# A change to a kernel

A Trainium2 kernel in raw Bass. Each change is traced through the code before it is run; then its result is given, and at the end why.

## The inputs

From the reference program:

~~~python
kernel_name = 'mk_macaron_d1_jaxref_r8_542a7a'
_drawn_inputs = setup_inputs
def setup_inputs(seed: int=0):
    np.random.seed(seed)
    _w = jnp.asarray
    def _L0_attn_setup():
        import jax, jax.numpy as jnp
        import numpy as np
        B, L, D, H = (4, 128, 128, 16)
        HD = D // H
        MAX_LEN = 128
        SCALE = HD ** 0.5
        def _rel_idx(seq_len):
            r = jnp.arange(seq_len)
            dist = r[None, :] - r[:, None]
            return jnp.clip(dist, -MAX_LEN, MAX_LEN) + MAX_LEN
        key = jax.random.key(seed)
        ks = jax.random.split(key, 7)
        sd = 1.0 / np.sqrt(D)
        x = jax.random.normal(ks[0], (B, L, D), dtype=jnp.float32)
        Wq = jax.random.normal(ks[1], (D, D), dtype=jnp.float32) * sd
        Wk = jax.random.normal(ks[2], (D, D), dtype=jnp.float32) * sd
        Wv = jax.random.normal(ks[3], (D, D), dtype=jnp.float32) * sd
        Wo = jax.random.normal(ks[4], (D, D), dtype=jnp.float32) * sd
        pek = jax.random.normal(ks[5], (2 * MAX_LEN + 1, HD), dtype=jnp.float32) / np.sqrt(HD)
        pev = jax.random.normal(ks[6], (2 * MAX_LEN + 1, HD), dtype=jnp.float32) / np.sqrt(HD)
        return {'x': x, 'Wq': Wq, 'Wk': Wk, 'Wv': Wv, 'Wo': Wo, 'pek': pek, 'pev': pev}
    _L0_attn_in = _L0_attn_setup()
    def _L0_ffn_setup():
        import jax, jax.numpy as jnp
        import numpy as np
        B, S, D = (4, 512, 128)
        DD = 4 * D
        N_EXPERTS = 8
        CAPACITY = 1.0
        LN_EPS = 1e-05
        key = jax.random.key(seed)
        ks = jax.random.split(key, 8)
        s1 = 1.0 / np.sqrt(D)
        s2 = 1.0 / np.sqrt(DD)
        return {'x': jax.random.normal(ks[0], (B, S, D), jnp.float32), 'gate_w': jax.random.normal(ks[1], (N_EXPERTS, D), jnp.float32) * 0.02, 'ln_w': jnp.ones((D,), jnp.float32), 'ln_b': jnp.zeros((D,), jnp.float32), 'fc1s': jax.random.normal(ks[2], (N_EXPERTS, DD, D), jnp.float32) * s1, 'b1s': jax.random.normal(ks[3], (N_EXPERTS, DD), jnp.float32) * s1, 'fc2s': jax.random.normal(ks[4], (N_EXPERTS, D, DD), jnp.float32) * s2, 'b2s': jax.random.normal(ks[5], (N_EXPERTS, D), jnp.float32) * s2}
    _L0_ffn_in = _L0_ffn_setup()
    _d = {'L0_attn_x': _L0_attn_in['x'], 'L0_attn_Wq': _L0_attn_in['Wq'], 'L0_attn_Wk': _L0_attn_in['Wk'], 'L0_attn_Wv': _L0_attn_in['Wv'], 'L0_attn_Wo': _L0_attn_in['Wo'], 'L0_attn_pek': _L0_attn_in['pek'], 'L0_attn_pev': _L0_attn_in['pev'], 'L0_ffn_gate_w': _L0_ffn_in['gate_w'], 'L0_ffn_ln_w': _L0_ffn_in['ln_w'], 'L0_ffn_ln_b': _L0_ffn_in['ln_b'], 'L0_ffn_fc1s': _L0_ffn_in['fc1s'], 'L0_ffn_b1s': _L0_ffn_in['b1s'], 'L0_ffn_fc2s': _L0_ffn_in['fc2s'], 'L0_ffn_b2s': _L0_ffn_in['b2s']}
    _x0 = _d['L0_attn_x']
    _d['L0_attn_x'] = jax.random.normal(jax.random.fold_in(jax.random.key(seed), 1), (16, 256, 128), dtype=_x0.dtype)
    del _x0
    return _d
def setup_inputs(seed=0):
    import zlib
    import numpy as np
    out = dict(_drawn_inputs(seed))
    spreads = {'L0_ffn_ln_w': (1.0, 0.6), 'L0_ffn_ln_b': (0.0, 0.8)}
    factors = {'L0_ffn_b1s': 8.0, 'L0_ffn_b2s': 8.0}
    for name, (base, spread) in spreads.items():
        noise = np.random.default_rng([zlib.crc32(name.encode()), seed]).standard_normal(out[name].shape)
        drawn = base * np.exp(spread * noise) if base else spread * noise
        out[name] = jnp.asarray(drawn.astype(out[name].dtype))
    for name, factor in factors.items():
        out[name] = (out[name] * factor).astype(out[name].dtype)
    return out
~~~

## The kernel

This version passes the check below. Parts that the changes do not touch are left out, as marked.

~~~python
from contextlib import ExitStack
import concourse.bass as bass
from concourse import mybir
F32 = mybir.dt.float32
BF16 = mybir.dt.bfloat16
I32 = mybir.dt.int32
U32 = mybir.dt.uint32
ALU = mybir.AluOpType
ACT = mybir.ActivationFunctionType
AX = mybir.AxisListType
P = 128
class Tally:
    def __init__(self, sem):
        self.sem, self.n, self.base = sem, 0, 0
# ... lines 15 to 20 left out
def macaron_block(nc, x, wq, wk, wv, wo, pek, pev, gate_w, ln_w, ln_b, fc1s, b1s, fc2s, b2s, out):
    NB, L, D = x.shape
    E, FF, _ = fc1s.shape
# ... lines 24 to 35 left out
    with ctx:
        def sem(name):
            return ctx.enter_context(nc.semaphore(name))
        ARENA = 52000
        arena = ctx.enter_context(nc.sbuf_tensor("arena", [P, ARENA], F32))
        psum = ctx.enter_context(nc.psum_tensor("banks", [P, 8, 512], F32))
        taken = [0]
        H, HD = 16, D // 16
        NP = NB // 2
# ... lines 45 to 52 left out
        assert L == 2 * P and H * HD == D and TERMS * 2 * HD <= 96
        def place(words, at=None):
            at = taken[0] if at is None else at
            taken[0] = max(taken[0], at + words)
            assert taken[0] <= ARENA, taken[0]
            return arena[:, at:at + words], at
        ident, _ = place(P)
        ones_bf = place(P // 2)[0].bitcast(BF16)
# ... lines 61 to 106 left out
        mask_bf, gt_bf, eq_bf, sel_bf = (place(P)[0].bitcast(BF16).rearrange("p (h n) -> p h n", h=2)
                                         for _ in range(4))
        scan, place_t = (place(2 * P)[0].rearrange("p (h n) -> p h n", h=2) for _ in range(2))
        pos_i, lo_i, hi_i = (place(ET)[0].bitcast(I32) for _ in range(3))
        lo_bf, hi_bf = (place(ET // 2)[0].bitcast(BF16) for _ in range(2))
        neg_mean = place(NT)[0]
        idx_p, _ = place(E * HI)
        idx_i = place(E * HI)[0].bitcast(I32)
        idx = place(E * NJ)[0].bitcast(U32)
        eqhi = place(ET * HI // 2)[0].bitcast(BF16).rearrange("p (b n) -> p b n", b=HI)
        taken[0] = PHASE
        probs, at_probs = place(3 * 2 * H * P)
        probs = probs.rearrange("p (k n q) -> p k n q", k=3, n=2 * H)
        q_st, at_q = place(2 * H * PT // 2)
        q_st = q_st.bitcast(BF16).rearrange("p (r h c n) -> p r h c n", r=2, h=H, c=2)
        k_st, at_k = place(2 * H * PT // 2)
        k_st = k_st.bitcast(BF16).rearrange("p (r h n) -> p r h n", r=2, h=H)
# ... lines 124 to 133 stand in the diff
        own_q = place(4)[0]
        lane_i, lane_f = place(1)[0].bitcast(I32), place(1)[0]
        sums = place(4 * P)[0].rearrange("p (c n) -> p c n", c=4)
        assert taken[0] <= ARENA
        q_words = arena[:, at_q:at_q + H * PT].rearrange("p (h c n) -> p h c n", c=2, n=PT // 4)
        k_words = arena[:, at_k:at_k + H * PT].rearrange("p (h n) -> p h n", n=PT // 2)
        an = place(NT * D, at_probs)[0].rearrange("p (t d) -> p t d", d=D)
        anT = place(NT * D, at_probs + NT * D)[0]
        part = place(4 * 3 * 256, at_probs + 2 * NT * D)[0].bitcast(BF16).rearrange("p (r w n) -> p r w n", r=4, w=3)
        rest = place(2 * 512, at_probs + 2 * NT * D + 3072)[0].rearrange("p (r n) -> p r n", r=2)
        QT = TOK // 4
        quarter = [place(4 * QT, at_q + 4 * QT * b)[0].rearrange("p (w n) -> p w n", w=4) for b in (0, 2, 1, 3)]
        o_all, o_inv, o_rel, o_nat = ([a[:, w] for a in quarter] for w in range(4))
        def by_et(a):
            return a.rearrange("p (e t) -> p e t", e=E)
        table = [nc.dram_tensor(f"table{n}", [TOK, GW], F32).ap() for n in range(2)]
        x_mid = nc.dram_tensor("x_mid", [TOK, D], F32).ap()
        out_rows = out.rearrange("b l d -> (b l) d")
        total = [x_mid, out_rows]
        qs = nc.dram_tensor("query_parts", [3, HD, H, TOK], BF16).ap()
        ks = nc.dram_tensor("key_parts", [3, HD, H, TOK], BF16).ap()
        pv_ext = nc.dram_tensor("rel_v_extended", [PW, HD], F32).ap()
        o_dram = nc.dram_tensor("head_outputs", [H, 32, TOK], F32).ap()
        o_rows = o_dram.rearrange("(g j) d n -> (j d) g n", j=4)
        inv_dram = nc.dram_tensor("inverse_sums", [H, TOK], F32).ap()
        r_dram = nc.dram_tensor("relative_outputs", [P, H, 2 * P], F32).ap()
# ... lines 160 to 186 left out
        s_yT = sem("yT_ready")
        s_h, s_g = sem("fc1_ready"), sem("gelu_ready")
        s_o, s_os = sem("fc2_ready"), sem("out_scaled")
        s_sc = sem("scattered")
        s_back = sem("x_reloaded")
        s_ffn = sem("experts_done")
        s_pe1 = sem("rel_v_extended_stored")
        s_rk = sem("rel_k_rows_loaded")
        s_rv = sem("rel_v_loaded")
        s_ext = sem("rel_k_parts_ready")
        s_an, s_anT = sem("attention_input_ready"), sem("attention_input_transposed")
        s_pj, s_p1, s_p1r = sem("projection_ready"), sem("first_part_ready"), sem("rest_ready")
        s_p2, s_part, s_pst = sem("second_part_ready"), sem("parts_ready"), [sem(f"parts_stored{i}") for i in range(4)]
        s_vp, s_vr = sem("values_projected"), sem("values_read")
        s_parity = sem("parity_rows_ready")
        s_zero = sem("attention_buffers_cleared")
        s_load = [sem(f"pair_loaded{i}") for i in range(2)]
# ... lines 204 to 211 stand in the diff
        s_ost = [sem(f"head_outputs_stored{i}") for i in range(2)]
        s_rst = sem("relative_outputs_stored")
        s_sum, s_inv, s_invst = sem("sums_loaded"), sem("sums_inverted"), sem("inverse_sums_stored")
        s_all = [sem(f"head_outputs_loaded{c}") for c in range(4)]
        s_rel = [sem(f"relative_outputs_loaded{c}") for c in range(4)]
        s_turned = sem("relative_outputs_in_token_order")
        s_nat = sem("outputs_normalised")
        s_wo, s_wor = sem("output_projected"), sem("output_added")
        block = ctx.enter_context(nc.Block())
        TR = (0, 1)
        B_GATE, B_CNT, B_IDX = 2, 3, 3
        H_B, O_B = (4, 5), (6, 7)
        NWB = 2 * E
        NXB = NT // 4
        NAB = NWB + NXB
        NYB = E
        TRN = NWB + NXB + NYB
# ... lines 229 to 231 left out
        def in_pairs(engine, pair):
            pair(0, 0, 0)
            with engine.Fori(0, NP // 2 - 1) as i:
                pair(2 * i + 1, 1, i)
                pair(2 * i + 2, 0, i + 1)
            pair(NP - 1, 1, NP // 2 - 1)
# ... lines 238 to 240 left out
        SLOTS = [(0, 0, False), (0, 2, False), (1, 0, False), (1, 2, False)] + \
                [(b, q, True) for b in range(2) for q in range(4, 8)]
        NS = len(SLOTS)
# ... lines 244 to 247 left out
        def chunks(pr, i):
            return 8 * pr - 4 + (TAIL.index(i) if isinstance(pr, int) and pr == NP else i)
# ... lines 250 to 253 left out
        T_BANK, O_BANK = 6, 7
        WO_BANK = (4, 5)
        TAIL_BANK = (O_BANK, 0, 2, 3, 1)
        def stacked(pr, r):
            for a, b in RUNS:
                for c in range(2):
                    lanes = slice((TERMS * c + a) * HD, (TERMS * c + b) * HD)
                    q = qs[Q_PART[a], 0:HD, :, bass.ds(pr * PT + c * L, L)]
                    q = q.unsqueeze(0).to_broadcast([b - a, HD, H, L])
# ... lines 263 to 279 left out
        def load_inverses(engine, c):
            src = bass.AP(inv_dram.tensor, c * QT, [[TOK, H], [0, HD], [1, QT]])
# ... lines 282 to 284 left out
        def tr_bank(k):
            return psum[:, TR[k % 2], :]
        @block.sync
        def _(sp):
            xr = x.rearrange("b l d -> (b l) d").rearrange("(t p) d -> p t d", p=P)
            for c in range(4):
                sp.dma_start(x_sb[:, 8 * c:8 * c + 8, :], xr[:, 8 * c:8 * c + 8, :]).then_inc(s_x[c], 16)
            sp.dma_start(logit[0:E, 0:D], gate_w).then_inc(s_par, 16)
            sp.dma_start(logit[0:E * NC, D:2 * D], b1s.rearrange("e (c p) -> (e c) p", p=P)).then_inc(s_par, 16)
            sp.dma_start(lnw, ln_w.unsqueeze(1)).then_inc(s_par, 16)
            sp.dma_start(lnb, ln_b.unsqueeze(1)).then_inc(s_par, 16)
            for i, w in enumerate((wq, wk, wv, wo)):
                sp.dma_start(hT[:, 0, i, 0:D], w).then_inc(s_par, 16)
            sp.dma_start(hT[:, 1, 0, 0:2 * HD].rearrange("p (t d) -> p t d", t=2),
                         pek[0:2 * P, :].rearrange("(t p) d -> p t d", p=P)).then_inc(s_par, 16)
            sp.dma_start(b2_all, b2s.unsqueeze(0).to_broadcast([P, E, D])).then_inc(s_b2, 16)
            sp.dma_start(pv_ext[0:P - 1, :], pev[0:1, :].to_broadcast([P - 1, HD])).then_inc(s_pe1, 16)
            sp.dma_start(pv_ext[P - 1:3 * P - 1, :], pev[0:2 * P, :]).then_inc(s_pe1, 16)
            def expert_layer(n):
                if n:
                    sp.wait_ge(s_wor, NT // 4)
                for h in range(2):
                    es = slice(4 * h, 4 * h + 4)
                    sp.dma_start(raw1[:, es], fc1s[es].rearrange("e (c p) d -> p e c d", p=P)).then_inc(s_raw, 16)
                    sp.dma_start(raw2[:, es], fc2s[es].rearrange("e d f -> d e f")).then_inc(s_raw, 16)
                sp.wait_ge(s_init, n + 1)
                sp.dma_start(total[n].rearrange("(t p) d -> p t d", p=P), x_sb).then_inc(s_acc, 16)
                sp.wait_ge(s_z, 2 * n + 2)
                sp.dma_start(table[n].rearrange("(t p) g -> p t g", p=P), zt).then_inc(s_tab, 16)
                sp.wait_ge(s_idxi, n + 1)
                for r in range(4):
                    sp.dma_start(idx[32 * r:32 * r + 32, :],
                                 idx_i[0:32, 32 * r:32 * r + 32].bitcast(U32)).then_inc(s_idxd, 16)
            sp.wait_ge(s_ext, 1)
            sp.wait_ge(s_const, 9)
            for t in range(TERMS):
                for c in range(2):
                    r = (TERMS * c + t) * HD
                    sp.dma_start(rel_k[r:r + HD, 0:PW - 2], ext_part[:, K_PART[t], 1 - c:PW - 1 - c]).then_inc(s_rk, 16)
            def attention():
                sp.wait_ge(s_ffn, 1)
                xm = x_mid.rearrange("(t p) d -> p t d", p=P)
                for c in range(4):
                    sp.dma_start(x_sb[:, 8 * c:8 * c + 8, :], xm[:, 8 * c:8 * c + 8, :]).then_inc(s_x[c], 16)
                sp.wait_ge(s_pe1, 32)
                sp.dma_start(rel_v, bass.AP(pv_ext.tensor, 0, [[HD, P], [1, 2 * P * HD]])).then_inc(s_rv, 16)
                loads = list(stacked(0, 0))
                for i in range(2 * NP):
                    sp.wait_ge(s_part, i + 1)
                    dst = (qs if i % 2 == 0 else ks)[:, :, :, PT * (i // 2):PT * (i // 2) + PT]
                    sp.dma_start(dst.rearrange("w d h n -> (d h) w n"), part[:, i % 4]).then_inc(s_pst[i % 4], 16)
                    if i == 4:
                        for b in range(2):
# ... lines 338 to 350 stand in the diff
                sp.wait_ge(s_rst, 16 * (NP + 1))
                load_relative(sp, 3)
            expert_layer(0)
            attention()
            expert_layer(1)
        @block.gpsimd
        def _(pool):
            def step(i):
                s_pool.inc(i)
                pool.wait_ge(s_pool.sem, s_pool.now())
            step(pool.memset(ident, 0.0))
            pool.affine_select(out=ident, in_=ident, compare_op=ALU.not_equal, fill=1.0, base=0,
                               pattern=[[-1, P]], channel_multiplier=1).then_inc(s_const, 1)
            step(pool.memset(same_bf, 0.0))
            for b in range(4):
                last = pool.memset(same_bf[32 * b:32 * b + 32, 32 * b:32 * b + 32], 1.0)
            last.then_inc(s_const, 1)
# ... lines 368 to 370 left out
            pool.memset(ones_bf, 1.0).then_inc(s_const, 1)
# ... lines 372 to 387 left out
            def expert_layer(n):
# ... lines 389 to 395 left out
                pool.tensor_tensor(hot_hi[:, 0], eqhi, tile_bf.unsqueeze(1).to_broadcast([P, HI, ET]),
# ... lines 397 to 414 left out
                AHEAD = 5
                for e in range(AHEAD):
                    gather(e)
                pool.wait_ge(s_acc, 16 * (n + 1))
                for e in range(E):
                    scatter(e)
                    if e + AHEAD < E:
                        gather(e + AHEAD)
                    elif n == 0 and e < E - 1:
                        q, i = 2 * H // 4, e - (E - AHEAD)
                        pool.memset(k_words[96:P, q * i:q * i + q], 0.0).then_inc(s_zero, 1)
                        pool.wait_ge(s_zero, i + 2)
                pool.wait_ge(s_sc, 64 * (n + 1) * E)
                pool.nop().then_inc(s_ffn, 1)
            def settled(semaphore, value):
                reach(pool, semaphore, value)
                pool.wait_ge(s_const, 9)
# ... lines 432 to 438 stand in the diff
                                       ALU.subtract).then_inc(s_part, 1)
                for i in range(2 * NP):
                    third_part(i)
                def pair(pr, r, k):
                    first, last = isinstance(pr, int) and pr == 0, isinstance(pr, int) and pr == NP - 1
                    if first:
                        pool.wait_ge(s_vr, NT // 4)
                    if not first:
                        settled(s_chunk, 8 * pr - 7)
                    pool.tensor_copy(v_pair[:, r], v_all[:, bass.ds(pr * 4, 4)]).then_inc(s_vpair, 1)
                    if first:
                        for i in range(4):
                            pool.wait_ge(s_pst[i], 16 * (NP // 2))
                    loads = [] if last else list(stacked(pr + 1, 1 - r))
                    if loads:
                        settled(s_score, NS * pr)
                    def load_some(n):
# ... lines 456 to 466 left out
                    if last:
                        for i in range(2):
                            pool.wait_ge(s_ost[i], 16 * 2 * (NP - 2))
                        pool.wait_ge(s_rst, 16 * (NP - 1))
                        for c in range(3):
                            load_sums(pool, c)
                        pool.wait_ge(s_score, NS * (NP - 1))
# ... lines 474 to 488 left out
                    if last:
# ... lines 490 to 495 left out
                        pool.wait_ge(s_score, NS * NP)
# ... lines 497 to 499 left out
                        store_heads(AV_LATER1, NP, 2 * pr + 1, 1)
                        for b in range(2):
                            pool.wait_ge(s_ost[b], 16 * 2 * NP)
# ... lines 503 to 509 left out
                in_pairs(pool, pair)
# ... lines 511 to 514 left out
        def _(act):
# ... lines 516 to 520 left out
            def parameters():
# ... lines 522 to 525 left out
                nc.scalar.copy(ext[:, 0:P - 1], tr_bank(0)[0:HD, P:P + 1].to_broadcast([HD, P - 1]))
                nc.scalar.copy(ext[:, 3 * P - 1:3 * P], tr_bank(0)[0:HD, P:P + 1]).then_inc(s_trf, 1)
                act.wait_ge(s_tr, 2)
                nc.scalar.copy(wT[:, 0:2].rearrange("p w (d h) -> p w d h", h=H),
                               tr_bank(1)[:, 0:2 * D].rearrange("p (w h d) -> p w d h", w=2, h=H))
                nc.scalar.copy(wT[:, 2:4], tr_bank(1)[:, 2 * D:4 * D].rearrange("p (w d) -> p w d", w=2)
                               ).then_inc(s_trf, 1)
            def expert_layer(n):
# ... lines 534 to 559 left out
                for e in range(E):
                    for c in range(NC):
# ... lines 562 to 565 left out
                        nc.scalar.activation(hT[:, e % 2, c, :], psum[:, H_B[k % 2], :], ACT.Gelu_apprx_tanh,
                                             bias=b1T[:, e * NC + c:e * NC + c + 1]).then_inc(s_g, 1)
                    if n == 0:
# ... lines 569 to 571 left out
                        nc.scalar.copy(q_words[96:P, 4 * e:4 * e + 4],
                                       parity[96:P, :].unsqueeze(1).unsqueeze(3).to_broadcast([32, 4, 2, P])
                                       ).then_inc(s_parity, 1)
            def attention():
                def first_part(i):
                    act.wait_ge(s_pj, i + 1)
                    if i >= 4:
                        act.wait_ge(s_pst[i % 4], 16 * (i // 4))
                    nc.scalar.copy(part[:, i % 4, 0, :], psum[:, 2 + i % 2, :]).then_inc(s_p1, 1)
# ... lines 581 to 583 left out
                def turned(c):
# ... lines 585 to 588 left out
                turned(0)
                root(QUARTERS[1])
                for c in range(4):
                    if c == 0:
                        turned(1)
                    first_part(4 * c)
                    for i in range(4 * c, 4 * c + 4):
# ... lines 596 to 598 left out
                        if i % 4 == 0 and 1 <= c < 3:
                            turned(c + 1)
                        if i % 4 == 1 and c < 2:
                            root(QUARTERS[c + 2])
                    for k in (2 * c, 2 * c + 1):
                        act.wait_ge(s_vp, k + 1)
                        nc.scalar.copy(v_all[:, 4 * k:4 * k + 4, :, 0:HD],
                                       psum[:, 4 + k % 2, :].rearrange("p (t h d) -> p t h d", t=4, h=H)
                                       ).then_inc(s_vr, 1)
                def exp(s, pr):
                    b, q, later = SLOTS[s]
                    s, g = s % NS, NS * pr + s
# ... lines 611 to 617 left out
                    heads = slice(H * b, H * b + H)
                    if later:
                        dst = probs[:, 1:3, heads, 32 * (q - 4):32 * (q - 4) + 32]
                    else:
                        dst = probs[:, 0, heads, 32 * q:32 * q + 64].rearrange("p h (u n) -> p u h n", u=2)
                    r = s % 3
                    nc.scalar.activation(dst, psum[:, 2 * r:2 * r + 2, :].rearrange("p u (h n) -> p u h n", h=H),
                                         ACT.Exp, scale=HD ** -0.5).then_inc(s_prob, 1)
                def read_heads(pr, i, bank=O_BANK):
                    act.wait_ge(s_chunk, chunks(pr, i))
                    reach(act, s_ost[i % 2], 16 * (2 * pr + {4: -1, 5: 0, 6: 0, 7: 1}[i]))
                    nc.scalar.copy(o_sb[:, i % 2], psum[:, bank, :].rearrange("p (g n) -> p g n", g=4)
                                   ).then_inc(s_chr, 1)
                def pair(pr, r, k):
                    first = isinstance(pr, int) and pr == 0
                    for s in range(NS):
                        if s == 0 and not first:
                            read_heads(pr - 1, AV_LATER0)
                        if s == 8 and not first:
                            read_heads(pr, AV_LATER1)
                        if s in (9, 10):
                            read_heads(pr, AV_EARLY[s - 9])
                        if s >= 2 or not first:
                            exp(s - 2, pr)
                in_pairs(act, pair)
                read_heads(NP - 1, AV_LATER0)
                for s in (-2, -1):
                    exp(s, NP)
                read_heads(NP, AV_LATER1, TAIL_BANK[AV_LATER1])
                for c in range(4):
                    act.wait_ge(s_rel[c], 16 * HD)
                    nat = o_nat[c].rearrange("p (n j c) -> p j n c", j=4, c=4)
                    for u in range(4):
                        last = nc.scalar.copy(nat[:, :, :, u],
                                              o_rel[c].rearrange("p (j r n) -> p j r n", j=4, r=4)[:, :, 3 - u, :])
                    last.then_inc(s_turned, 1)
            expert_layer(0)
            attention()
            expert_layer(1)
        @block.tensor
        def _(pe):
            pe.wait_ge(s_const, 9)
            pe.wait_ge(s_par, 144)
            pe.transpose(tr_bank(0)[:, 0:E * NC], logit[0:E * NC, D:2 * D], ident[0:E * NC, 0:E * NC])
            pe.transpose(tr_bank(0)[:, E * NC:E * NC + E], logit[0:E, 0:D], ident[0:E, 0:E])
            for t in range(2):
                last = pe.transpose(tr_bank(0)[0:HD, P + P * t:2 * P + P * t], hT[:, 1, 0, HD * t:HD * t + HD], ident)
            last.then_inc(s_tr, 1)
            for i in range(4):
                last = pe.transpose(tr_bank(1)[:, D * i:D * i + D], hT[:, 0, i, 0:D], ident)
            last.then_inc(s_tr, 1)
            def expert_layer(n):
# ... lines 670 to 675 left out
                def gate(k):
                    pe.wait_ge(s_trf, 2 + n * (NAB + NXB) + k + 1)
                    for t in range(4 * k, 4 * k + 4):
                        last = pe.matmul(psum[:, B_GATE, E * t:E * t + E], xnT[:, P * t:P * t + P], gwT,
                                         start=True, stop=True)
                    return last
                for k in range(NXB):
                    pe.wait_ge(s_xn, n * NXB + k + 1)
                    bank = bank_of(k)
                    for c in range(4):
                        last = pe.transpose(bank[:, P * c:P * c + P], xn[:, 4 * k + c, :], ident)
# ... lines 687 to 691 left out
                for h in range(2):
                    last = pe.transpose(psum[:, B_GATE, P * h:P * h + P], score[:, P * h:P * h + P], ident)
                last.then_inc(s_scT, 1)
                with pe.Fori(0, SCORE_BITS // UNROLL) as i:
                    for u in range(UNROLL):
                        pe.wait_ge(s_mask, i * UNROLL + (n * SCORE_BITS + u + 1))
                        pe.matmul(psum[:, B_CNT, 0:2], same_bf, lane_cnt, start=True, stop=True).then_inc(s_cnt, 1)
                pe.wait_ge(s_pre, 2 * n + 1)
                pe.matmul(psum[:, B_CNT, 0:2], same_bf, lane_tot[:, 0:2], start=True, stop=True)
                pe.matmul(psum[:, B_CNT, 2:4], before_bf, lane_tot[:, 2:4], start=True, stop=True).then_inc(s_prer, 1)
                pe.wait_ge(s_pre, 2 * n + 2)
                pe.matmul(psum[:, B_CNT, 4:6], before_bf, lane_tot[:, 0:2], start=True, stop=True).then_inc(s_prer, 1)
                pe.wait_ge(s_q, n + 1)
                for h in range(2):
                    last = pe.transpose(psum[:, B_GATE, P * h:P * h + P], place_t[:, h, :], ident)
                last.then_inc(s_qT, 1)
                pe.wait_ge(s_raw, 64 * (n + 1))
                for k in range(NWB):
                    bank, e = bank_of(NXB + k), k // 2
                    for c in range(NC):
                        src = raw2[:, e, P * c:P * c + P] if k % 2 else raw1[:, e, c, :]
                        last = pe.transpose(bank[:, P * c:P * c + P], src, ident)
# ... lines 714 to 716 left out
                for e in range(E):
                    for t in range(NT):
                        last = pe.matmul(psum[0:LO, B_IDX, 2 * HI * e:2 * HI * e + 2 * HI],
# ... lines 720 to 722 left out
                def turn_rows(e):
                    pe.wait_ge(s_rows[e], 64 * (n + 1))
                    bank = bank_of(NWB + NXB + e)
                    for j in range(NJ):
                        last = pe.transpose(bank[:, P * j:P * j + P], rows[:, e * NJ + j, 0:D], ident)
                    last.then_inc(s_tr, 1)
                def first_half(e):
                    pe.wait_ge(s_yT, n * E + e + 1)
                    for c in range(NC):
# ... lines 732 to 734 left out
                        pe.matmul(psum[:, H_B[k % 2], :], w1T[:, e, P * c:P * c + P], yT[:, e % 2, :],
                                  start=True, stop=True).then_inc(s_h, 1)
                def second_half(e):
# ... lines 738 to 740 left out
                    for j in range(NJ):
                        o = psum[:, O_B[e % 2], P * j:P * j + P]
# ... lines 743 to 755 left out
            def attention():
                def turn(c):
                    for k in (2 * c, 2 * c + 1):
# ... lines 759 to 761 left out
                        for t in range(4):
                            last = pe.transpose(tr_bank(2 + TRN + k)[:, P * t:P * t + P], an[:, 4 * k + t, :], ident)
# ... lines 764 to 766 left out
                for c in range(4):
                    for i in range(4 * c, 4 * c + 4):
                        if i % 4 == 2 and 1 <= c < 3:
                            turn(c + 1)
                        pe.wait_ge(s_trf, 2 + NAB + i // 2 + 1)
                        if i >= 2:
                            pe.wait_ge(s_p1r, i - 1)
                        cols = anT[:, PT * (i // 2):PT * (i // 2) + PT]
                        if i % 2 == 0:
                            cols = cols.rearrange("p (b a c) -> p c b a", b=2, c=2)
                        pe.matmul(psum[:, 2 + i % 2, :], wT[:, i % 2, :], cols, start=True, stop=True).then_inc(s_pj, 1)
                    for k in (2 * c, 2 * c + 1):
                        if k >= 2:
                            pe.wait_ge(s_vr, k - 1)
                        for t in range(4):
                            last = pe.matmul(psum[:, 4 + k % 2, P * t:P * t + P],
                                             anT[:, P * (4 * k + t):P * (4 * k + t) + P], wT[:, 2, :],
                                             start=True, stop=True)
                        last.then_inc(s_vp, 1)
                pe.wait_ge(s_p1r, 2 * NP)
                pe.wait_ge(s_vr, NT // 4)
                pe.wait_ge(s_rk, 16 * 2 * TERMS)
# ... lines 789 to 794 stand in the diff
                    for u in range(2):
                        qu, kb = (q, u) if later else (q + u, 0)
                        sc = psum[:, 2 * (s % 3) + u, :].rearrange("p (h c a) -> p h c a", h=H, c=2)
                        for a in range(16):
                            y = 2 * P - 2 - 2 * (16 * qu + a) + P * kb
                            pe.matmul(sc[:, :, :, a], rel_k[:, y:y + P], q_st[:, r, :, :, P * b + 16 * qu + a],
                                      start=(a == 0), stop=False, skip_group_check=True)
                        for h in range(H):
                            last = pe.matmul(sc[:, h], k_st[:, r, h, L * b + P * kb:L * b + P * kb + P],
                                             q_st[:, r, h, :, P * b + 16 * qu:P * b + 16 * qu + 16],
                                             start=False, stop=False, skip_group_check=True)
                        if u == 0 and turn:
                            turn_maxima(s - 1, pr)
                    last.then_inc(s_score, 1)
                def turn_maxima(s, pr):
                    g = NS * pr + s
# ... lines 811 to 822 stand in the diff
                    if first == 0:
                        if i == REL_LATER[0]:
                            pe.wait_ge(s_prob, NS * pr)
                        if i == AV_EARLY[0]:
                            pe.wait_ge(s_vpair, pr + 1)
                        if i > AV_LATER1:
                            pe.wait_ge(s_prob, NS * pr + {5: 2, 6: 4, 7: 8}[i])
                        if bank != O_BANK:
                            pe.wait_ge(s_prob, NS * NP - (2 if i == 1 else 0))
                        elif 1 <= i <= 4:
                            pe.wait_ge(s_rrd, relative_chunks(pr, i - 1))
                        else:
                            reach(pe, s_chr, value_chunks(pr, i - 1) if i else value_chunks(pr - 1, AV_LATER0))
                    blocks = ((1, 0), (2, 1)) if later else ((0, 0),)
                    for u in range(first, last):
                        if i >= AV_LATER1:
                            batch = 1 if i in (AV_LATER1, AV_EARLY[1]) else 0
                            buffer = 1 - r if i == AV_LATER1 else r
                            for blk, kb in blocks:
                                for j in range(4):
                                    end = pe.matmul(psum[32 * j:32 * j + HD + 1, bank, P * u:P * u + P],
                                                    v_pair[:, buffer, 2 * batch + kb, 4 * u + j, :],
                                                    probs[:, blk, H * batch + 4 * u + j, :],
                                                    start=(kb == 0), stop=(kb == len(blocks) - 1), skip_group_check=True)
                            continue
                        for blk, kb in blocks:
                            for j in range(4):
                                q0 = 16 * (4 * (i % 2) + u) + 4 * j
                                x = 2 * P - 4 - (q0 + (P if later else 0) - P * kb)
                                at, a = 32 * (q0 // 32), q0 % 32 // 2
                                qs4 = probs[:, blk, :, at:at + 32].rearrange("p n (c a) -> p n c a", c=2)
                                end = pe.matmul(psum[32 * j:32 * j + 32, bank, P * u:P * u + P],
                                                rel_v[:, HD * x:HD * x + 32], qs4[:, :, :, a:a + 2],
                                                start=(kb == 0), stop=(kb == len(blocks) - 1), skip_group_check=True)
                    if last == 4:
                        end.then_inc(s_chunk, 1)
                def pair(pr, r, k):
                    first = isinstance(pr, int) and pr == 0
                    if isinstance(pr, int) and pr == 0:
                        pe.wait_ge(s_first, 16 * LOADS)
                    else:
                        pe.wait_ge(s_load[r], 16 * LOADS * (k + r))
                    for s in range(NS):
                        scores(s, pr, r, turn=s >= 1 or not first)
                        if s >= 2 or not first:
                            subtract_maxima(s - 2, pr)
                        if s >= 8 or not first:
                            chunk(*CHUNK_AT[s], pr, r)
                in_pairs(pe, pair)
                turn_maxima(-1, NP)
                subtract_maxima(-2, NP)
                for i in TAIL:
                    if i == AV_LATER1:
                        subtract_maxima(-1, NP)
                    chunk(i, 0, 4, NP, 0, TAIL_BANK[i])
                for k in range(NT // 4):
# ... lines 879 to 881 left out
                    for t in range(4):
                        last = pe.matmul(psum[:, WO_BANK[k % 2], P * t:P * t + P],
# ... lines 884 to 889 left out
        def _(dve):
            v = nc.vector
            def step(i):
                s_dve.inc(i)
                dve.wait_ge(s_dve.sem, s_dve.now())
# ... lines 895 to 916 left out
            def normalise(src, dst, done, tiles=range(NT)):
                inverse_deviations(tiles)
                for t in tiles:
                    i = v.tensor_scalar(dst[:, t, 0:D], src[:, t, :], mv[:, t, 0:1], rstd[:, t:t + 1],
                                        ALU.subtract, ALU.mult)
                    if t % 4 == 3:
                        i.then_inc(done, 1)
            def parts_of_pek():
                dve.wait_ge(s_trf, 1)
                step(v.tensor_copy(ext_part[:, 0], ext))
                step(v.tensor_tensor(ext_rest, ext, ext_part[:, 0], ALU.subtract))
                step(v.tensor_copy(ext_part[:, 1], ext_rest))
                v.tensor_tensor(ext_part[:, 2], ext_rest, ext_part[:, 1], ALU.subtract).then_inc(s_ext, 1)
            def expert_layer(n):
# ... lines 931 to 943 left out
                lg = psum[:, B_GATE, 0:ET].rearrange("p (t e) -> p t e", e=E)
                lv = logit.rearrange("p (t e) -> p t e", e=E)
                step(v.tensor_reduce(lmax, lg, AX.X, ALU.max))
                v.tensor_tensor(lv, lg, lmax.unsqueeze(2).to_broadcast([P, NT, E]),
                                ALU.subtract).then_inc(s_centred, 1)
                step(row_statistics(xn, range(NT // 2, NT)))
                dve.wait_ge(s_exp, n + 1)
                step(v.tensor_reduce(lsum, lv, AX.X, ALU.add))
                step(v.reciprocal(lsum, lsum))
                v.tensor_tensor(by_et(score).rearrange("p e t -> p t e"), lv,
                                lsum.unsqueeze(2).to_broadcast([P, NT, E]), ALU.mult).then_inc(s_scored, 1)
# ... lines 955 to 962 left out
                step(v.tensor_copy(score_t, psum[:, B_GATE, 0:2 * P].rearrange("p (h n) -> p h n", h=2)))
# ... lines 964 to 966 left out
                with dve.Fori(0, SCORE_BITS // UNROLL) as i:
                    s_dve.base = i * PER
                    for u in range(UNROLL):
# ... lines 970 to 973 left out
                        step(v.tensor_tensor(seen, cand, bits[:, u + 1:u + 2].to_broadcast([P, 2]), ALU.bitwise_xor))
                        dve.wait_ge(s_cnt, i * UNROLL + (n * SCORE_BITS + u + 1))
                        step(v.scalar_tensor_tensor(out=flip, in0=psum[:, B_CNT, 0:2], scalar=float(CAP),
                                                    in1=bits[:, u:u + 1].to_broadcast([P, 2]),
# ... lines 978 to 993 left out
                step(v.tensor_copy(carry_at, psum[:, B_CNT, 2:4]))
                step(v.tensor_tensor(need, psum[:, B_CNT, 0:2], carry_at, ALU.add))
# ... lines 996 to 1004 left out
                step(v.tensor_copy(carry_at, psum[:, B_CNT, 4:6]))
# ... lines 1006 to 1010 left out
                step(v.tensor_scalar(pos_i, psum[:, B_GATE, 0:ET], -1.0, None, ALU.add))
# ... lines 1012 to 1024 left out
                si = psum[0:LO, B_IDX, 0:2 * HI * E].rearrange("p (e w b) -> p e w b", e=E, w=2)
# ... lines 1026 to 1031 left out
                def scale(e):
# ... lines 1033 to 1037 left out
                    step(v.tensor_tensor(osb[:, e % 2], psum[:, O_B[e % 2], :].rearrange("p (j d) -> p j d", j=NJ),
                                         b2_all[:, e].unsqueeze(1).to_broadcast([P, NJ, D]), ALU.add))
# ... lines 1040 to 1062 left out
            def attention():
# ... lines 1064 to 1072 left out
                def rest_of(i):
# ... lines 1074 to 1076 left out
                    v.tensor_tensor(rest[:, i % 2, :], psum[:, 2 + i % 2, :], part[:, i % 4, 0, :],
                                    ALU.subtract).then_inc(s_p1r, 1)
# ... lines 1079 to 1082 left out
                    step(statistics(c))
                    variances(range(8 * c, 8 * c + 8))
                    normalise(x_sb, an, s_an, range(8 * c, 8 * c + 8))
                for c in range(4):
                    ahead = c + 2 < 4
                    tiles = range(8 * c + 16, 8 * c + 24)
                    rest_of(4 * c)
                    if ahead:
                        last = statistics(c + 2)
                    rest_of(4 * c + 1)
                    if ahead:
                        step(last)
                        variances(tiles)
                    rest_of(4 * c + 2)
                    rest_of(4 * c + 3)
                    if ahead:
                        normalise(x_sb, an, s_an, tiles)
# ... lines 1100 to 1124 stand in the diff
                        dve.wait_ge(s_rr, relative_chunks(pr, i) - 1)
                    else:
                        dve.wait_ge(s_rst, 16 * pr)
                    v.tensor_tensor(r_tmp.rearrange("p (n q) -> p n q", q=4),
                                    psum[:, bank, :].rearrange("p (n q) -> p n q", q=4),
                                    own_q.unsqueeze(1).to_broadcast([P, P, 4]), ALU.mult).then_inc(s_rrd, 1)
                    dve.wait_ge(s_rrd, relative_chunks(pr, i))
                    u = 8 * (i in REL_LATER) + 4 * (i % 2)
                    v.tensor_reduce(r_sb[:, :, :, u:u + 4].rearrange("p h b u -> p u b h"),
                                    r_tmp.rearrange("p (u b h q) -> p u b h q", u=4, b=2, h=H),
                                    AX.X, ALU.add).then_inc(s_rr, 1)
                def pair(pr, r, k):
                    first = isinstance(pr, int) and pr == 0
                    for s in range(NS):
                        if s in (1, 2, 4, 6) and not first:
                            reduce_relative({1: 0, 2: 1, 4: 2, 6: 3}[s], pr)
                        if s >= 1 or not first:
                            rows_of_maxima(s - 1, pr)
                        partial_maxima(s, pr)
# ... lines 1144 to 1150 stand in the diff
                    s_dve.base = i * per
                    pair(2 * i + 1, 1, i)
                    pair(2 * i + 2, 0, i + 1)
                assert s_dve.n - start == per, (s_dve.n - start, per)
                s_dve.base, s_dve.n = 0, start + per * (NP // 2 - 1)
                pair(NP - 1, 1, NP // 2 - 1)
                rows_of_maxima(-1, NP)
                for i in range(4):
                    reduce_relative(i, NP, TAIL_BANK[i])
                def normalised(c):
                    dve.wait_ge(s_all[c], 32)
                    dve.wait_ge(s_turned, c + 1)
                    own = lambda a, u: a.rearrange("p (n c a) -> p n c a", c=2, a=16)[:, :, u, :]
                    tok = lambda u: o_nat[c].rearrange("p (n a c) -> p n a c", c=2, a=16)[:, :, :, u]
                    for u in range(2):
                        last = v.tensor_tensor(tok(u), tok(u), own(o_all[c], u), ALU.add)
                    step(last)
# ... lines 1168 to 1170 left out
                def residual(c):
                    for k in (2 * c, 2 * c + 1):
                        dve.wait_ge(s_wo, k + 1)
                        xk = x_sb[:, 4 * k:4 * k + 4, :]
                        v.tensor_tensor(xk, xk, psum[:, WO_BANK[k % 2], :].rearrange("p (t d) -> p t d", t=4),
# ... lines 1176 to 1223 left out
~~~

## The check

Each version is built for the chip and then run in the instruction-level simulator with its race detector on. The run must end, and the outputs must be finite and agree with the reference within bounds. A version can fail by a data race, a semaphore race, a deadlock, NaN or inf, wrong values, a read of memory that it has not written, or a refusal by the build. The simulator fills memory that was never written with NaN and refuses most reads of bytes that still belong to an earlier tile. The race detector takes semaphore waits and drains, with what follows from them, as order. Queue order serves between TensorE's matmuls and transposes, except in the row-tile case below; on another engine it does not order a compute instruction's write after an earlier compute instruction's read, whatever the distance. It also counts as data races, when nothing orders them, two engines on one PSUM bank and 32-partition quadrant, reads included; two matmuls from different row tiles of one tiling mode into one bank and quadrant; and two Pool instructions in which different Q7 cores both read or both write the same 16 partitions, the cores being counted from each operand's start partition. A wait on an engine's compute instruction covers its earlier compute instructions. Most reads of SBUF or PSUM bytes last written under another tensor's name are refused, padding included.

## Change 1, to the kernel above

~~~diff
--- before.py
+++ after.py
@@ -124,10 +124,11 @@
         v_all = place(NT * H * 9)[0].rearrange("p (t h n) -> p t h n", t=NT, h=H)
         v_pair = place(2 * 4 * H * 9)[0].rearrange("p (r t h n) -> p r t h n", r=2, t=4, h=H)
         rel_v = place(2 * P * HD)[0]
-        m_row = place(3 * 512)[0].bitcast(BF16).rearrange("p (r n) -> p r n", r=3)
         m_part = place(3 * 32)[0].rearrange("p (r n) -> p r n", r=3)
+        m_turn = place(3 * 32)[0].rearrange("p (r n) -> p r n", r=3)
         m_neg = place(32)[0]
-        m_hl = place(3 * 32)[0].bitcast(BF16).rearrange("p (r w n) -> p r w n", r=3, w=2)
+        m_wts = place(3 * 16)[0].bitcast(BF16).rearrange("p (r n) -> p r n", r=3)
+        eye2 = place(16)[0].bitcast(BF16)
         o_sb = place(2 * 512)[0].rearrange("p (r g n) -> p r g n", r=2, g=4)
         r_tmp = place(512)[0]
         r_sb = place(2 * H * 16)[0].rearrange("p (h b u) -> p h b u", h=H, b=2)
@@ -204,8 +205,8 @@
         s_first = sem("first_pair_loaded")
         s_vpair = sem("pair_values_ready")
         s_score, s_T, s_tT = sem("scores_ready"), sem("partial_maxima_ready"), sem("maxima_transposed")
-        s_row = sem("negated_maxima_ready")
-        s_m = [sem(f"maxima_row_loaded{i}") for i in range(3)]
+        s_row = sem("maxima_weights_ready")
+        s_eye = sem("maxima_constants_ready")
         s_sub, s_prob = sem("maxima_subtracted"), sem("probabilities_ready")
         s_chunk, s_chr = sem("outputs_ready"), sem("head_outputs_read")
         s_rr, s_rrd = sem("relative_outputs_reduced"), sem("relative_bank_read")
@@ -338,13 +339,6 @@
                             sp.wait_ge(s_pst[b], 16)
                     if i >= 4:
                         sp.dma_start(*loads.pop(0)).then_inc(s_first, 16)
-                def pair(pr, r, k):
-                    for s in range(NS):
-                        sp.wait_ge(s_row, NS * pr + s + 1)
-                        for w in range(2):
-                            sp.dma_start(m_row[w:w + 1, s % 3, :].rearrange("o (a b) -> o a b", a=32),
-                                         m_hl[0:32, s % 3, w, :]).then_inc(s_m[s % 3], 16)
-                in_pairs(sp, pair)
                 sp.wait_ge(s_score, NS * NP)
                 sp.wait_ge(s_rst, 16 * (NP - 1))
                 load_relative(sp, 2)
@@ -432,7 +426,11 @@
             def attention():
                 pool.dma_start(inv_dram[0:1, 0:P], ones_row[0:1, :]).then_inc(s_rst, 16)
                 pool.memset(v_all[:, :, :, HD:HD + 1], 1.0)
-                step(pool.memset(m_row, 0.0))
+                pool.memset(m_wts, 0.0)
+                step(pool.memset(eye2, 0.0))
+                step(pool.tensor_copy(eye2[0:32, :], ident[0:32, 0:32]))
+                pool.tensor_copy(eye2[32:64, :], ident[32:64, 32:64]).then_inc(s_eye, 1)
+                pool.wait_ge(s_eye, 1)
                 def third_part(i):
                     pool.wait_ge(s_p2, i + 1)
                     pool.tensor_tensor(part[:, i % 4, 2, :], rest[:, i % 2, :], part[:, i % 4, 1, :],
@@ -789,6 +787,7 @@
                 pe.wait_ge(s_rv, 16)
                 pe.wait_ge(s_zero, 5)
                 pe.wait_ge(s_parity, E)
+                pe.wait_ge(s_eye, 1)
                 def scores(s, pr, r, turn):
                     b, q, later = SLOTS[s]
                     reach(pe, s_prob, NS * pr + s - 2)
@@ -811,12 +810,16 @@
                     pe.wait_ge(s_T, g + 1)
                     if not (isinstance(g, int) and g == 0):
                         reach(pe, s_row, g)
-                    pe.transpose(psum[0:32, T_BANK, 0:P], m_part[:, s % 3, :], ident).then_inc(s_tT, 1)
+                    pe.transpose(psum[0:32, T_BANK, 0:P], m_turn[:, s % 3, :], ident).then_inc(s_tT, 1)
                 def subtract_maxima(s, pr):
-                    pe.wait_ge(s_m[s % 3], 32 * (NS // 3 * pr + (s // 3) + 1))
+                    pe.wait_ge(s_row, NS * pr + s + 1)
+                    later = SLOTS[s][2]
                     for u in range(2):
-                        last = pe.matmul(psum[:, 2 * (s % 3) + u, :], ones_bf, m_row[:, s % 3, 512 * u:512 * u + 512],
-                                         start=False, stop=True, skip_group_check=True)
+                        for h in range(H):
+                            col = h if later else H * u + h
+                            last = pe.matmul(psum[:, 2 * (s % 3) + u, 32 * h:32 * h + 32],
+                                             m_wts[:, s % 3, col:col + 1].to_broadcast([P, P]), eye2,
+                                             start=False, stop=True, skip_group_check=True)
                     last.then_inc(s_sub, 1)
                 def chunk(i, first, last, pr, r, bank=O_BANK):
                     later = i in REL_LATER or i in (AV_LATER1, AV_LATER0)
@@ -1100,25 +1103,24 @@
                 def partial_maxima(s, pr):
                     g = NS * pr + s
                     dve.wait_ge(s_score, g + 1)
-                    later = SLOTS[s][2]
                     mp = m_part[:, s % 3, :]
-                    i = v.tensor_reduce(mp, psum[:, 2 * (s % 3):2 * (s % 3) + 2, :].rearrange("p u (h n) -> p (u h) n", n=32),
-                                        AX.X, ALU.max, apply_transpose=True)
-                    if not later:
-                        i.then_inc(s_T, 1)
-                        return
-                    step(i)
-                    m2 = mp.rearrange("p (u h) -> p u h", u=2)
-                    step(v.tensor_tensor(m2[:, 0, :], m2[:, 0, :], m2[:, 1, :], ALU.max))
-                    v.tensor_copy(m2[:, 1, :], m2[:, 0, :]).then_inc(s_T, 1)
+                    step(v.tensor_reduce(mp, psum[:, 2 * (s % 3):2 * (s % 3) + 2, :].rearrange("p u (h n) -> p (u h) n", n=32),
+                                         AX.X, ALU.max, apply_transpose=True))
+                    v.transpose(m_turn[:, s % 3, :], mp).then_inc(s_T, 1)
                 def rows_of_maxima(s, pr):
                     g = NS * pr + s
                     dve.wait_ge(s_tT, g + 1)
-                    hl = m_hl[0:32, s % 3]
-                    step(v.tensor_reduce(m_neg[0:32, :], psum[0:32, T_BANK, 0:P].rearrange("p (i q) -> p q i", i=4),
-                                         AX.X, ALU.max, negate=True))
-                    step(v.tensor_copy(hl[:, 0, :], m_neg[0:32, :]))
-                    v.tensor_tensor(hl[:, 1, :], m_neg[0:32, :], hl[:, 0, :], ALU.subtract).then_inc(s_row, 1)
+                    later = SLOTS[s][2]
+                    n = H if later else 2 * H
+                    turned = psum[0:32, T_BANK, 0:P]
+                    if later:
+                        turned = turned.rearrange("p (iu h) -> p h iu", h=H)
+                    else:
+                        turned = turned.rearrange("p (i uh) -> p uh i", i=4)
+                    wts = m_wts[:, s % 3, 0:n]
+                    step(v.tensor_reduce(m_neg[0:32, 0:n], turned, AX.X, ALU.max, negate=True))
+                    step(v.tensor_copy(wts[0:32], m_neg[0:32, 0:n]))
+                    v.tensor_tensor(wts[32:64], m_neg[0:32, 0:n], wts[0:32], ALU.subtract).then_inc(s_row, 1)
                 def reduce_relative(i, pr, bank=O_BANK):
                     dve.wait_ge(s_chunk, chunks(pr, i))
                     if i:
@@ -1144,7 +1146,7 @@
                         if isinstance(pr, int) and pr == NP - 1 and s == 5:
                             dve.wait_ge(s_sum, 48)
                             v.reciprocal(sums[:, 0:3], sums[:, 0:3]).then_inc(s_inv, 1)
-                per = 2 * (NS * 2 + 8 * 2)
+                per = 2 * NS * 3
                 pair(0, 0, 0)
                 start = s_dve.n
                 with dve.Fori(0, NP // 2 - 1) as i:
~~~

### Trace

1. Hunks in order.
 - Allocation: `m_row` (1536 words) and `m_hl` go. `m_turn` (96 words), `m_wts` (48 words, bf16 [P,3,32]) and `eye2` (16 words, bf16 [P,32]) come. Later buffers move down.
 - Semaphores: `s_m` goes, `s_row` is renamed, `s_eye` is new.
 - Sync: the per-slot DMA loop goes.
 - Pool: it clears `m_wts` and `eye2`, copies two identity blocks and raises `s_eye`.
 - Tensor: it waits on `s_eye`, transposes `m_turn` into bank 6, and subtracts by 16 narrow matmuls per `u`.
 - Vector: `partial_maxima` and `rows_of_maxima` are rewritten, and `per` becomes `2 * NS * 3`.

2. Values through `partial_maxima`. The score bank holds keys on partitions and (u h, n) along the row, 32 queries n per head. The reduce with `apply_transpose` gives mp[32i+n, uh], the maximum over key group i. `v.transpose(m_turn[...], mp)` turns each 32x32 block, so m_turn[32i+uh, n] holds it. The Trainium skill's VectorE page says this transpose works on 32x32 blocks only, and that is what the code needs: [128,32] is four blocks. The tensor transpose then gives psum[n, 32i+uh], shape [32,128], which matches `psum[0:32, T_BANK, 0:P]`.

3. Are the groupings in `rows_of_maxima` right? For early slots, `(i uh) -> uh i` with i=4 yields m_neg[n, uh], 32 columns. For later slots, `(iu h) -> h iu` with h=16 splits column 32i+16u+h as iu=2i+u. The eight values cover both key blocks, giving 16 columns. This is the fold that the removed `ALU.max` pair did. `wts` is 32 or 16 columns wide to match.

4. Subtraction product. lhsT is column `col` of `m_wts` repeated over 128 outputs, rhs is `eye2`. Output [m, n] = sum over k of wts[k,col]*eye2[k,n]. Rows 0-31 of `eye2` are ident[0:32,0:32]; rows 32-63 are ident[32:64,32:64], an identity also; rows 64-127 are zero. The sum is hi[n]+lo[n], for every key partition m. Columns 32h..32h+32 are head h; `col` is h for later slots and 16u+h for early ones. The 16 matmuls cover all 512 columns once. With start=False they add where `scores` has set the bits. Both operands are bf16, and a stationary operand with step 0 is inside the quoted weight-load step range. hi and lo are the same split as before, so precision stays.

5. Initialisation: does any matmul read NaN? Rows 64-127 of `m_wts` are written only by `pool.memset(m_wts, 0.0)`; `eye2` is cleared whole. `pe.wait_ge(s_eye, 1)` precedes the first score, and a wait on the last pool copy covers the earlier pool instructions. Columns 16-31 left stale by later slots are not read, since `col` < 16 there. The first vector write of `m_wts` follows `s_tT`, raised by the tensor engine after its `s_eye` wait, so it also follows the clear.

6. Pool cores. `eye2[32:64]` starts at partition 32, so core 0 writes partitions 32-47, which core 2 cleared in the memset. The step on the memset, then the step on the first copy, separate them; the memset of `m_wts` is covered too. The read of `ident[32:64]` crosses cores against the early `affine_select`, but `step(pool.memset(same_bf, 0.0))` came after that one. The final copy is followed by `pool.wait_ge(s_eye, 1)`. Copies fp32 to bf16 in SBUF are legal there.

7. `m_wts` reuse. Slot s=3 writes buffer 0, last read by subtract(0). The vector engine first waits `s_tT` >= 4, raised in turn_maxima(3), which sits inside scores(4). subtract(0) was issued in slot 2, so the wait covers it. Middle trip pr=3, s=7: turn(7) is in slot 8, subtract(4) in slot 6. Across a pair: s=-1 is buffer 2, as 11 is; s=-2 is buffer 1, as 10 is; the tail waits are 95 and 96, and rows(11) reaches 96. All ordered.

8. `m_turn` and `m_part` reuse. partial(3) rewrites `m_part` 0, read by the vector transpose of slot 0. Queue order would not serve. However, rows(0) waited on `s_tT` >= 1, whose tensor instruction waited on `s_T` >= 1, raised by that very transpose. The same wait covers the tensor engine's read of `m_turn` 0. The read after write between reduce and transpose is closed by the step.

9. `m_neg` and bank 6. rows(s) rewrites `m_neg`, read by the last subtract of rows(s-1). turn(s) does `reach(pe, s_row, g)`, so `s_tT` = g+1 implies that subtract is complete. The same reach protects bank 6 from a transpose over a vector read. At g=0 there is no earlier reader in attention.

10. Score banks. subtract(s) writes the two banks that partial(s) read. It waits for `s_row` >= g+1, later on the vector engine than the stepped reduce. `s_sub` still comes from the last matmul of u=1, hence covers u=0. The row tiles are all full height (K=128), so no two tiles share the bank.

11. Could waiting directly hang? Slot s of the tensor engine: scores(s), turn(s-1) needing partial(s-1), subtract(s-2) needing `s_row` for s-2. The vector order is rows(s-2), partial(s-1), rows(s-1), partial(s). rows(s-2) needs only turn(s-2), issued one slot earlier. No cycle.

12. Step count. Partial has one step, rows two: three per slot. A non-first pair has 12 of each, so 36, and the loop body of two pairs 72. `per` = 2*12*3 = 72; the assertion holds. `reduce_relative` makes no step.

13. Removed Sync waits. They went up to `s_row` = 96. The next action is still held by `sp.wait_ge(s_score, NS * NP)` and `s_rst`; load_relative's target lies in `q_st`/`k_st` space, whose readers are the score matmuls that `s_score` counts. `s_rst` increments are spaced by `dve.wait_ge(s_rst, 16 * pr)`. No lost order shows.

14. New placement. Counted from the old `m_row` start, `m_wts` is at 224-272 and `eye2` at 272-288, both inside what the passing pool memset cleared at the same point. `o_sb` onward moves down 1472 words, so space only shrinks. The overlays at `at_q` and `at_probs` do not move. The first writes of `own_q` and `lane_i` are in left-out lines, so their order against expert buffers now beneath them cannot be settled here.

15. Operands. The vector subtract has both inputs at partition 0, hence one quadrant, and writes at partition 32, a quadrant start. Only one PSUM input occurs in any vector instruction.

16. Weighing. No fault follows from the printed lines. The riskiest new access is the direct vector write of `m_wts` against matmuls three slots back, closed by `dve.wait_ge(s_tT, g + 1)`. The residue is the shifted buffers with unseen first writes. The forecast is that the version passes.

Verdict before the run: it passes the check (chance of passing: 85 in 100).

### Result

The version failed with a data race.

~~~text
RaceCondition: Single-core race (core 0)
WRITE(arena) without proper synchronization with prior op READ(arena) that updates parts_stored0 to 64, but this WRITE only waited on parts_stored0 >= 48. The prior op is SDMA packets on HWDGE queue of SP (qSPDynamicHW) engines 0,1,2,3,4,5,6,7,8,9,10,11,12,13,14,15 (#61 on engine 0).
Prior Instruction I-137 :  SP DMACopy wait:S[parts_ready]>=13 out=[dt.bfloat16@query_parts_set+3072:[[4096, 128], [524288, 3], [1, 512]]] in=[dt.bfloat16@arena_set+30554:[[104000, 128], [512, 3], [1, 512]]] queue=qSPDynamicHW mode=Copy oob_is_err=True cce_op=AluOpType.bypass single_packet=False ant_dge_precooked=True  update:S[parts_stored0]+=16
Current Instruction I-1366 : ACT Activation wait:S[maxima_subtracted]>=5 out=[dt.float32@arena_set+11181:[[52000, 128], [4096, 2], [128, 16], [1, 32]]] in=[dt.float32@banks_set+1024:[[4096, 128], [1, 1024]], 0, 0.3535533905932738, 0] func=ActivationFunctionType.Exp  update:S[probabilities_ready]++1
~~~

## Trying a fix

The message's write, waiting on `maxima_subtracted`>=5, is slot 4's `Exp`, the first into `probs[:, 2]`. Its output starts at word 11181; one step of 4096 gives 15277, the `part` word (bf16 30554) that SP's store for i=12 reads. That store takes `parts_stored0` to 64; ACT's `first_part(12)` waited only for 48. The deleted `m_row` DMAs used the same SP rings: their writes followed the store's reads, and `s_m` carried this to the tensor engine and `s_sub` to ACT. Waiting on `s_row` instead drops that order; step 13 missed it. ACT waits for all four final counts, since all of `part` lies under `probs[:, 2]`. Each store follows `s_part`, so the waits also order Pool's reads of `rest`. Pool's own waits hold only Pool.

~~~diff
--- before.py
+++ after.py
@@ -638,4 +638,6 @@
                         if s >= 2 or not first:
                             exp(s - 2, pr)
+                for i in range(4):
+                    act.wait_ge(s_pst[i], 16 * (NP // 2))
                 in_pairs(act, pair)
                 read_heads(NP - 1, AV_LATER0)
~~~

The four stores per semaphore give 16 * (NP // 2) = 64, the final count, so every `part` read ends before any `exp` writes `probs`. ACT has already issued its part copies, and SP's stores need nothing from later ACT work, so no cycle arises. No increment remains to race with these waits. The remaining risk is another order that the deleted SP transfers carried, or a first write of a shifted buffer in left-out lines; passing remains likely. Chance of passing: 86 in 100.

The patched version passed the check.

The run confirms the cause: with ACT's four waits the check passes, though the patched version was not run on a chip. The patch cures the fault and keeps the change. Even the first `probs[:, 0]` writes, which do not overlie `part`, now wait for the stores. "Pool's own waits hold only Pool" goes too far: they precede its next `s_vpair` increment, for which the tensor engine waits in pair 1. For slot 4 of pair 0 that is too late.

## Why change 1 failed

A write over a DMA's source on all of its partitions, as here, needs an order after that DMA's reads on every SDMA engine it uses; waiting for its full count gives that. The removed `m_row` transfers gave it because their outer dimensions are 32 on both sides, for which the Trainium skill's DMA page gives k=16, as for the 128-row store. A chip is exposed too: nothing orders the overwrite after the store's reads on all 16 engines, so stored query parts could be corrupted. How often was not run.

The trace in hindsight. Step 13 is where it went wrong. It listed the waits of the removed Sync loop, `s_row` up to 96, and concluded "No lost order shows". It never asked what the loop's increments, `.then_inc(s_m[s % 3], 16)`, had proved to their waiter about earlier stores on the `sp` queue: that their reads were over. Step 11 examined the direct wait on `s_row` for a hang and not for lost order.

Step 14 noted that the overlays at `at_q` and `at_probs` do not move and looked no further at them, although unmoved overlays can still lose their ordering. Step 16's "No fault follows from the printed lines" is false for the same reason.

The printed code showed the gap. `first_part` waits for `16 * (i // 4)`, at most 48. The Pool engine's wait for `16 * (NP // 2)` comes after its `s_vpair` increment of pair 0, so that increment does not carry the wait to other engines.

To carry over. When a change removes a DMA whose semaphore another engine waited on, list what that completion also proved about earlier DMAs on the same queue and SDMA engines. Then find, for each overlay of their source buffers, another order before the first overwrite: a wait for the earlier DMA's full count, or for that of a later DMA whose writes follow those reads on every ring they use.
